# A change to a kernel

A Trainium2 kernel in raw Bass. Each change is traced through the code before it is run; then its result is given, and at the end why.

## The kernel

This version passes the check below. Parts that the changes do not touch are left out, as marked.

~~~python
from contextlib import ExitStack
import numpy as np
import concourse.bass as bass
from concourse import mybir
F32 = mybir.dt.float32
F32R = mybir.dt.float32r
F16 = mybir.dt.float16
BF16 = mybir.dt.bfloat16
I32 = mybir.dt.int32
ALU = mybir.AluOpType
ACT = mybir.ActivationFunctionType
AX = mybir.AxisListType
P = 128
# ... lines 14 to 20 stand in the diff
SLOTS = 39
LAMBDA_INIT = 0.8 - 0.6
class Names:
# ... lines 24 to 30 left out
    def sem(self, name):
        sem = self.nc.alloc_semaphore(f"{self.prefix}_{name}")
        self.sems.append(sem)
        return sem
    def sb(self, name, shape, dt):
        return self.ctx.enter_context(self.nc.sbuf_tensor(f"{self.prefix}_{name}", shape, dt))
    def ps(self, name, shape, dt):
        return self.ctx.enter_context(self.nc.psum_tensor(f"{self.prefix}_{name}", shape, dt))
def wait_apart(engine, sem, value, made):
    if not isinstance(value, int):
        value = engine.compute_val(value)
        engine.wait_ge(made, 1)
    engine.wait_ge(sem, value)
class Steps:
    def __init__(self, engine, sem, per_round):
        self.engine, self.sem, self.per_round = engine, sem, per_round
    def begin(self, g):
        self.g, self.k = g, 0
    def __call__(self, instruction, apart=None):
# ... lines 50 to 56 left out
    def end(self):
        assert self.k == self.per_round, self.k
class ExpertWeights:
    def __init__(self, nc, ctx, w):
        self.w = w
        D, E = w["router_T"].shape
        NE, H = E + 1, w["w1"].shape[2]
        NC = H // P
        nm = Names(nc, ctx, "exp")
# ... lines 66 to 69 left out
        self.router_hi = nm.sb("router_hi", [P, E], F16)
        self.router_lo = nm.sb("router_lo", [P, E], F16)
        self.rbias = nm.sb("rbias", [P, E], F32)
        self.ident_h = nm.sb("ident_h", [P, P], F16)
        self.earlier = nm.sb("earlier", [P, P], F16)
        self.ones = nm.sb("ones", [P, P], F16)
        self.region = nm.sb("region", [P, E], F32)
# ... lines 77 to 86 stand in the diff
    H = ew.up_hi.shape[3]
    NC = H // P
# ... lines 89 to 108 stand in the diff
        rstd = nm.sb("rstd", [P, NT], F32)
        shift = nm.sb("shift", [P, NT], F32)
        xn = nm.sb("xn", [P, 2, TG, P], F32)
        xh = nm.sb("xh", [P, NT, 2, P], F16)
        xT = nm.sb("xT", [P, NG, 2, GN], F16)
        logits = nm.sb("logits", [P, TB, E], F32)
        rest = nm.sb("rest", [P, TB, E], F32)
        equal = nm.sb("equal", [P, TB, E], F32)
        count = nm.sb("count", [P, TB, E], F32)
        going = nm.sb("going", [P, TB, E], F32)
        top = nm.sb("top", [P, 2, TB], F32)
        chosen = nm.sb("chosen", [P, 2, NT, E], F32)
        either = nm.sb("either", [P, NB, TB + 1, E], F16)
        base = nm.sb("base", [P, TB, E], F32)
        placed = nm.sb("placed", [P, 2, TB, E], F32)
# ... lines 124 to 127 left out
        run = nm.sb("run", [P, E], F32)
        rows = nm.sb("rows", [P, 2, NT], I32)
        gap = nm.sb("gap", [P, NT], F32)
        tgap = nm.sb("tgap", [P, NT], F32)
# ... lines 132 to 139 left out
        end = nm.sb("end", [P, 1], F32)
# ... lines 141 to 144 left out
        pad_rows = nm.sb("pad_rows", [P, 2], I32)
# ... lines 146 to 156 left out
        y_sb = nm.sb("y_sb", [P, YR, J, P], F32)
        yg = nm.sb("yg", [P, 2, TG, 2, P], F32)
        t_ps = nm.ps("t_ps", [P, 2, 2 * GN], F16)
# ... lines 160 to 170 stand in the diff
        down_split = nm.sem("down_split")
        router_split = nm.sem("router_split")
        idents = nm.sem("idents")
# ... lines 174 to 179 left out
        xn_lo = nm.sem("xn_lo")
        xT_in_psum = nm.sem("xT_in_psum")
        xT_ready = nm.sem("xT_ready")
        logits_in_psum = nm.sem("logits_in_psum")
        either_ready = nm.sem("either_ready")
        ranks_in_psum = nm.sem("ranks_in_psum")
        rows_ready = nm.sem("rows_ready")
        scattered = nm.sem("scattered")
        gap_ready = nm.sem("gap_ready")
        tgap_ready = nm.sem("tgap_ready")
        tables_ready = nm.sem("tables_ready")
        pads_ready = nm.sem("pads_ready")
        y_rows_ready = nm.sem("y_rows_ready")
        zeroed = nm.sem("zeroed")
# ... lines 194 to 215 left out
        s_done = nm.sem("s_done")
        s_added = nm.sem("s_added")
        block = ctx.enter_context(nc.Block())
# ... lines 219 to 231 stand in the diff
                    sp.dma_start(up[:, e, 1, :], w3).then_inc(up_in[e], 16)
                sp.dma_start(down[:, 0:E], w["w2"].rearrange("e (c p) d -> p e c d", p=P)).then_inc(down_in, 16)
                sp.dma_start(down[:, E], w["sw2"][0].rearrange("(c p) d -> p c d", p=P)).then_inc(down_in, 16)
            if later:
                later.load(sp)
            if first_layer:
                sp.wait_ge(zeroed, 1)
                spare = ew.xs[E * REGION:E * REGION + P * PAD]
                sp.dma_start(spare.rearrange("(p r) d -> p (r d)", p=P), ew.zeros[:]).then_inc(spare_in, 16)
            def fetch_rows(s):
# ... lines 242 to 244 left out
                sp.dma_start(xg[:, s % XR], ew.xs[bass.ds(row, SLOT)].rearrange("(j p) d -> p j d", p=P)).then_inc(row_in[s % XR], 16)
# ... lines 246 to 248 left out
            sp.wait_ge(scattered, (2 * NT + 2) * 16)
# ... lines 250 to 258 left out
        def _(pool):
            def rstd_of(g):
# ... lines 261 to 274 stand in the diff
                for t in range(TG):
                    for i in range(2):
                        nc.gpsimd.indirect_dma_start(
# ... lines 278 to 294 stand in the diff
                    pool.wait_ge(y_in_psum, s - HR + 1)
                nc.gpsimd.tensor_tensor(h_lo[:, s % HR], h[:, s % 2], h_hi[:, s % HR], ALU.subtract).then_inc(lo_ready, 1)
            for i in range(YR):
                pool.wait_ge(y_stored[i], 16 * len(range(i, SLOTS, YR)))
# ... lines 299 to 302 left out
        def _(a):
            def split_high(e):
                a.wait_ge(up_in[e], 32)
                nc.scalar.activation(ew.up_hi[:, e], up[:, e], ACT.Copy).then_inc(up_hi_done, 1)
            def normalise(g):
                a.wait_ge(shift_ready, g + 1)
                if g >= 2:
                    a.wait_ge(xn_lo, g - 1)
                for t in range(TG):
# ... lines 312 to 325 stand in the diff
                    a.wait_ge(s_g, n + 1)
# ... lines 327 to 332 stand in the diff
                    if n >= HR:
# ... lines 334 to 354 stand in the diff
                    a.wait_ge(g_ready, s + 1)
                    if s >= 2:
                        a.wait_ge(h_ready, s - 1)
                    nc.scalar.activation(act[:, s % 2], g_ps[:, s % 2], ACT.Silu).then_inc(act_ready, 1)
                if s >= 3:
# ... lines 360 to 363 left out
                    nc.scalar.activation(y_sb[:, n % YR].rearrange("p j d -> p (j d)"), o_ps[:, n % 2, 0:J * P], ACT.Copy).then_inc(y_ready, 1)
                if s < SLOTS:
                    a.wait_ge(h_ready, s + 1)
# ... lines 367 to 377 stand in the diff
                for t in range(g * TG, (g + 1) * TG):
                    last = nc.vector.bn_aggr(mv[:, t], stats[:, t])
                step(last)
                nc.vector.tensor_scalar(var[:, g * TG:(g + 1) * TG], mv[:, g * TG:(g + 1) * TG, 1], LN_EPS, None,
                                        ALU.add).then_inc(var_ready, 1)
            def shift_of(g):
                dve.wait_ge(rstd_ready, g + 1)
                tiles = slice(g * TG, (g + 1) * TG)
                nc.vector.scalar_tensor_tensor(shift[:, tiles], mv[:, tiles, 0], -1.0, rstd[:, tiles], ALU.mult,
                                               ALU.mult).then_inc(shift_ready, 1)
            def low(g):
# ... lines 389 to 417 stand in the diff
                place, spare = ew.pad_of[:, E:E + 1], ew.pad_of[:, E + 1:E + 2]
                nc.vector.tensor_tensor(one_row[:], end[:], place, ALU.add)
                step(nc.vector.tensor_scalar(end_up[:], end[:], float(PAD - 1), None, ALU.add))
                step(nc.vector.tensor_scalar(end_up[:], end_up[:], PAD.bit_length() - 1, None, ALU.logical_shift_right))
                nc.vector.tensor_tensor(pad_rows[:, 0:1], end_up[:], place, ALU.add)
# ... lines 423 to 426 left out
                nc.vector.tensor_tensor(pad_rows[:, 1:2], one_row[:], to_spare[:], ALU.add).then_inc(pads_ready, 1)
            def make_tables():
# ... lines 429 to 444 left out
            def make_y_rows():
                step(nc.vector.tensor_tensor(later_by[:], upto[:], slots_of[:], ALU.subtract))
                step(nc.vector.tensor_tensor(later_by[:], later_by[:], ew.region[:], ALU.subtract))
                step(nc.vector.tensor_tensor(shifted[:].rearrange("p k t e -> p (k t) e"), chosen[:].rearrange("p k t e -> p (k t) e"),
                                             later_by[:].unsqueeze(1).broadcast_to([P, 2 * NT, E]), ALU.mult))
# ... lines 450 to 456 stand in the diff
                dve.wait_ge(up_hi_done, n + 1)
                nc.vector.tensor_tensor(ew.up_lo[:, e], up[:, e], ew.up_hi[:, e], ALU.subtract).then_inc(up_split, 1)
            def split_down(part):
                dve.wait_ge(down_in, 32)
                step(nc.vector.tensor_copy(ew.down_hi[:, part], down[:, part]))
                nc.vector.tensor_tensor(ew.down_lo[:, part], down[:, part], ew.down_hi[:, part], ALU.subtract).then_inc(down_split, 1)
            def shared_h(g):
                for c in range(NC):
                    n = g * NC + c
                    dve.wait_ge(s_act, n + 1)
                    dve.wait_ge(s_u, n + 1)
                    if n >= 2:
                        dve.wait_ge(s_lo, n - 1)
                    nc.vector.tensor_tensor(h[:, c], act[:, c], u_ps[:, c], ALU.mult).then_inc(s_h, 1)
            def shared_low(g):
                for c in range(NC):
                    n = g * NC + c
                    dve.wait_ge(s_hi, n + 1)
                    if n >= HR:
                        dve.wait_ge(s_done, (n - HR) // NC + 1)
                    nc.vector.tensor_tensor(h_lo[:, n % HR], h[:, c], h_hi[:, n % HR], ALU.subtract).then_inc(s_lo, 1)
            def shared_add(g):
                dve.wait_ge(s_done, g + 1)
                xs = x[:, g * TG:(g + 1) * TG].rearrange("p t d -> p (t d)")
                nc.vector.scalar_tensor_tensor(xs, o_ps[:, 0], 0.5, xs, ALU.mult, ALU.add).then_inc(s_added, 1)
            def keep_gT(s):
                dve.wait_ge(gT_in_psum, s + 1)
# ... lines 484 to 534 stand in the diff
                if s + 1 < SLOTS:
                    keep_gT(s + 1)
                dve.wait_ge(act_ready, s + 1)
                dve.wait_ge(u_ready, s + 1)
# ... lines 539 to 544 stand in the diff
                dve.wait_ge(fetched[k % 2], 16 * 2 * TG * (k // 2 + 1))
                for i in range(2):
# ... lines 547 to 556 left out
        def _(pe):
            def transpose_x(g):
                pe.wait_ge(xn_lo, g + 1)
                if g >= 2:
                    pe.wait_ge(xT_ready, g - 1)
                for part in range(2):
                    for t in range(TG):
                        c0 = part * GN + t * P
                        last = nc.tensor.transpose(t_ps[:, g % 2, c0:c0 + P], xh[:, g * TG + t, part], ew.ident_h[:])
                last.then_inc(xT_in_psum, 1)
            def router_product(g):
# ... lines 568 to 588 stand in the diff
                    n = g * NC + c
                    for which, ps, done in ((0, g_ps, s_g), (1, u_ps, s_u)):
                        if n >= 2:
                            pe.wait_ge(s_act if which == 0 else s_h, n - 1)
                        cols = slice(c * P, (c + 1) * P)
# ... lines 594 to 596 left out
            def shared_down(g):
# ... lines 598 to 619 left out
            experts = {}
# ... lines 621 to 636 left out
            def expert_down(s):
# ... lines 638 to 641 left out
                for j in range(J):
                    n = 0
                    for c in range(NC):
                        cols = slice(c * SLOT + j * P, c * SLOT + (j + 1) * P)
                        for hp, wp in ((h_hi, ew.down_hi), (h_hi, ew.down_lo), (h_lo, ew.down_hi)):
                            rhs = wp[:, bass.ds(e, 1), c].rearrange("p a d -> p (a d)")
                            last = nc.tensor.matmul(o_ps[:, s % 2, j * P:(j + 1) * P], hp[:, s % HR, cols], rhs,
                                                    start=(n == 0), stop=(n == 3 * NC - 1))
# ... lines 650 to 670 stand in the diff
            pe.wait_ge(tables_ready, 1)
            pe.wait_ge(s_added, NG)
# ... lines 673 to 682 left out
            pe.wait_ge(y_ready, SLOTS)
class LaterWeights:
    def __init__(self, nc, ctx, w):
# ... lines 686 to 688 left out
        nm = Names(nc, ctx, "later")
# ... lines 690 to 701 left out
        D, QKV = w["wqkv"].shape
# ... lines 703 to 715 left out
    def load(self, sp):
        w = self.w
        sp.dma_start(self.wqkv[:], w["wqkv"]).then_inc(self.diff_in, 16)
        sp.dma_start(self.qkv_bias[:], w["qkv_bias"].broadcast_to(self.qkv_bias.shape)).then_inc(self.diff_in, 16)
        sp.dma_start(self.diff_wo[:], w["wo_T"]).then_inc(self.diff_in, 16)
        sp.dma_start(self.wo_bias[:], w["wo_bias"].broadcast_to([P, P])).then_inc(self.diff_in, 16)
# ... lines 722 to 725 left out
        sp.dma_start(self.lam_in[:], w["lam"].unsqueeze(0).broadcast_to(self.lam_in.shape)).then_inc(self.diff_in, 16)
        sp.dma_start(self.q1[:], w["fc1_q"]).then_inc(self.ffn_in, 16)
        sp.dma_start(self.s1[:], w["fc1_scales"].broadcast_to(self.s1.shape)).then_inc(self.ffn_in, 16)
        sp.dma_start(self.q2[:], w["fc2_q"].rearrange("(c p) d -> p c d", p=P)).then_inc(self.ffn_in, 16)
        sp.dma_start(self.s2[:], w["fc2_scales"].unsqueeze(0).broadcast_to(self.s2.shape)).then_inc(self.ffn_in, 16)
        sp.dma_start(self.cols[:], w["ffn1_cols"]).then_inc(self.ffn_in, 16)
        sp.dma_start(self.bias2[:], w["fc2_bias"].broadcast_to([P, P])).then_inc(self.ffn_in, 16)
# ... lines 733 to 736 left out
        sp.dma_start(self.lin_rows[:], w["rows"]).then_inc(self.lin_in, 16)
# ... lines 738 to 740 left out
def dequantized_weights(nc, ctx, later):
    F = later.q1.shape[1]
    NC = F // P
    nm = Names(nc, ctx, "deq")
# ... lines 745 to 749 left out
    with ExitStack() as inner:
# ... lines 751 to 756 left out
        def _(dve):
            dve.wait_ge(later.ffn_in, later.FFN_LOADS)
# ... lines 759 to 765 left out
            nc.vector.tensor_tensor(lo1[:], w1[:], hi1[:].bitcast(F32), ALU.subtract).then_inc(own, 1)
            nc.vector.tensor_tensor(lo2[:], w2[:], hi2[:], ALU.subtract).then_inc(own, 1)
            dve.wait_ge(own, 7)
    return dict(hi1=hi1, lo1=lo1, hi2=hi2, lo2=lo2, cols=cols, bias2=bias2)
def quantized_ffn(nc, tag, x, ident, neghalf, made, w, out_tiles=None, stored=None):
    NC = w["hi1"].shape[1] // P
    NG = x.shape[1] // TG - 1
    with ExitStack() as ctx:
        nm = Names(nc, ctx, tag)
# ... lines 775 to 825 left out
        def _(sp):
            if out_tiles is None:
                return
            for g in range(NG):
                sp.wait_ge(z_added, g + 1)
                tiles = slice(g * TG, (g + 1) * TG)
                sp.dma_start(out_tiles[:, tiles], x[:, tiles]).then_inc(stored, 16)
            sp.wait_ge(stored, 16 * NG)
        @block.gpsimd
        def _(pool):
            def scale_0(g, b):
                pool.wait_ge(var_ready, g + 1)
                nc.gpsimd.tensor_tensor(r0[:, b], var[:], neghalf[:, 0:TG], ALU.pow).then_inc(r0_ready, 1)
            def scale_1(g, b):
                pool.wait_ge(v1_ready, g + 1)
                nc.gpsimd.tensor_tensor(r1[:, b], v1[:], neghalf[:, 0:TG], ALU.pow).then_inc(r1_ready, 1)
            def add_bias(g):
                pool.wait_ge(x_kept, g + 1)
                xs = x[:, bass.ds(g * TG, TG)]
# ... lines 845 to 849 left out
            def group(g, b, is_first, prepares):
                for c in range(POOL_C):
# ... lines 852 to 854 left out
                    nc.gpsimd.tensor_tensor(y_lo[:, b, c], y[:, c], y_hi[:, b, c], ALU.subtract).then_inc(y_lo_pool, 1)
# ... lines 856 to 863 left out
        def _(a):
            def high(g, b):
                a.wait_ge(hT_copied, g + 1)
                nc.scalar.activation(hT_hi[:, b], hT[:], ACT.Copy).then_inc(hT_hi_ready, 1)
# ... lines 868 to 885 left out
        def _(dve):
            stats_step = Steps(dve, stats_own, 2)
            scales_step = Steps(dve, scales_own, 5)
            def statistics(g, b):
                stats_step.begin(g)
                for t in range(TG):
                    last = nc.vector.bn_stats(stats[:, t], x[:, g * TG + t])
                stats_step(last, made)
                for t in range(TG):
                    last = nc.vector.bn_aggr(mv[:, b, t], stats[:, t])
                stats_step(last)
                stats_step.end()
                nc.vector.tensor_scalar(var[:], mv[:, b, :, 1], LN_EPS, None, ALU.add).then_inc(var_ready, 1)
# ... lines 899 to 908 left out
            def normalise(g, b):
                dve.wait_ge(r1_ready, g + 1)
                nc.vector.tensor_tensor(r01[:, b], r0[:, b], r1[:, b], ALU.mult).then_inc(r01_ready, 1)
                dve.wait_ge(r01_ready, g + 1)
                for t in range(TG):
                    last = nc.vector.tensor_scalar(hn[:, t], x[:, g * TG + t], mv[:, b, t, 0:1], r01[:, b, t:t + 1],
                                                   ALU.subtract, ALU.mult)
                last.then_inc(hn_ready, 1)
# ... lines 917 to 925 left out
            def low(g, b):
                dve.wait_ge(hT_hi_ready, g + 1)
                nc.vector.tensor_tensor(hT_lo[:, b], hT[:], hT_hi[:, b].bitcast(F32), ALU.subtract).then_inc(hT_ready, 1)
            def add_z(g, b):
                dve.wait_ge(z_ready, g + 1)
                dve.wait_ge(x_biased, g + 1)
                xs = x[:, bass.ds(g * TG, TG)].rearrange("p t d -> p (t d)")
# ... lines 933 to 962 left out
        def _(pe):
# ... lines 964 to 1002 left out
def diff_attention(nc, tag, x, ident, neghalf, made, later):
# ... lines 1004 to 1006 left out
    S = 2 * P
    NB = (x.shape[1] - TG) // 2
# ... lines 1009 to 1018 left out
    with ExitStack() as ctx:
        nm = Names(nc, ctx, tag)
# ... lines 1021 to 1026 left out
        ident_h = nm.sb("ident_h", [P, P], F16)
# ... lines 1028 to 1122 left out
        def unit(u):
# ... lines 1124 to 1128 left out
        def _(sp):
# ... lines 1130 to 1274 left out
            def statistics(b):
                a_step.begin(b)
                for j in range(2):
                    last = nc.vector.bn_stats(stats[:, j], x[:, b * 2 + j])
                a_step(last, made)
                for j in range(2):
                    last = nc.vector.bn_aggr(mv[:, j], stats[:, j])
                a_step(last)
                a_step.end()
                nc.vector.tensor_scalar(var[:], mv[:, :, 1], LN_EPS, None, ALU.add).then_inc(var_ready, 1)
# ... lines 1285 to 1403 left out
        def _(pe):
            pe.wait_ge(prepared, 1)
            def scores(B, u, par):
# ... lines 1407 to 1418 left out
                else:
                    nc.tensor.matmul(out, ident_bf[:], mask[:].rearrange("p a b -> p (a b)"), start=True, stop=False,
                                     skip_group_check=True)
# ... lines 1422 to 1442 left out
            def values(b, pair, par):
# ... lines 1444 to 1452 left out
                for part in ((1,) if key else (1, 0)):
                    for w in (u, u + 1):
                        _, m0, n = unit(w)
# ... lines 1456 to 1568 left out
def linear_attention(nc, tag, x, ident, neghalf, made, later):
    NF = later.lin_wo.shape[1]
    CS = later.lin_c.shape[1]
    NG = x.shape[1] // TG - 1
    S = 2 * P
# ... lines 1574 to 1578 left out
    with ExitStack() as ctx:
        nm = Names(nc, ctx, tag)
        w_in, c_in, wo, cs2, b1, rows = later.lin_w, later.lin_c, later.lin_wo, later.lin_cs2, later.lin_b1, later.lin_rows
# ... lines 1582 to 1606 left out
        c_ps = nm.ps("c_ps", [P, GN], F32)
        lam_ps = nm.ps("lam_ps", [P, 2, GN], F32)
        v_ps = nm.ps("v_ps", [P, 2, GN], F32)
        o_ps = nm.ps("o_ps", [P, 2, GN], F32)
# ... lines 1611 to 1649 left out
        def _(pool):
# ... lines 1651 to 1673 left out
        def _(a):
            a.wait_ge(later.lin_in, later.LIN_LOADS)
            nc.scalar.activation(tbase[:], rows[:, 1:2], ACT.Tanh, scale=0.5).then_inc(base_ready, 1)
            def normalise(g, b):
                a.wait_ge(shift_ready, g + 1)
                if not early(g, 1):
                    a.wait_ge(xT_in_psum, g)
                for t in range(TG):
                    last = nc.scalar.activation(xn[:, t], x[:, g * TG + t], ACT.Identity, bias=shift[:, b, t:t + 1],
                                                scale=rstd[:, b, t:t + 1])
                last.then_inc(xn_ready, 1)
            def high(g, b):
                a.wait_ge(xT_in_psum, g + 1)
                nc.scalar.activation(xT_hi[:, b], tkq_ps[:], ACT.Copy).then_inc(xT_hi_ready, 1)
            def hidden(g):
                a.wait_ge(hid_in_psum, g + 1)
                nc.scalar.activation(hid[:], c_ps[0:CS], ACT.Tanh, bias=b1[:, 0:1]).then_inc(hid_ready, 1)
            def decay(g, b):
                a.wait_ge(lc_in_psum, g + 1)
                nc.scalar.activation(th[:], c_ps[:], ACT.Tanh, bias=half_b2[:, 0:1], scale=0.5).then_inc(th_ready, 1)
# ... lines 1694 to 1697 left out
                nc.scalar.activation(inside, th[:].rearrange("p (s t) -> p s t", t=S)[:, :, 1:], ACT.Identity,
                                     bias=lam_shift[:, 0:1], scale=lam_scale[:, 0:1]).then_inc(lam_raw, 1)
# ... lines 1700 to 1733 left out
        def _(dve):
# ... lines 1735 to 1737 left out
            def statistics(g, b):
                stats_step.begin(g)
                for t in range(TG):
                    last = nc.vector.bn_stats(stats[:, t], x[:, g * TG + t])
                stats_step(last, made)
                for t in range(TG):
                    last = nc.vector.bn_aggr(mv[:, b, t], stats[:, t])
                stats_step(last)
                stats_step.end()
                nc.vector.tensor_scalar(var[:], mv[:, b, :, 1], LN_EPS, None, ALU.add).then_inc(var_ready, 1)
            def shift_of(g, b):
                dve.wait_ge(rstd_ready, g + 1)
                nc.vector.scalar_tensor_tensor(shift[:, b], mv[:, b, :, 0], -1.0, rstd[:, b], ALU.mult, ALU.mult).then_inc(shift_ready, 1)
            def low(g, b):
                dve.wait_ge(xT_hi_ready, g + 1)
                nc.vector.tensor_tensor(xT_lo[:, b], tkq_ps[:], xT_hi[:, b].bitcast(F32), ALU.subtract).then_inc(xT_ready, 1)
# ... lines 1754 to 1760 left out
            dve.wait_ge(later.lin_in, later.LIN_LOADS)
# ... lines 1762 to 1769 left out
            nc.vector.tensor_scalar(half_b2[:], rows[:, 0:1], 0.5, None, ALU.mult).then_inc(prepared, 1)
# ... lines 1771 to 1791 left out
            def add_out(g, b):
                dve.wait_ge(y_used, (g + 1) * NF)
                xs = x[:, bass.ds(g * TG, TG)].rearrange("p t d -> p (t d)")
                nc.vector.tensor_tensor(xs, xs, o_ps[:, b], ALU.add).then_inc(x_added, 1)
# ... lines 1796 to 1815 left out
            dve.wait_ge(x_added, NG)
        @block.tensor
        def _(pe):
            def transpose_x(g):
                pe.wait_ge(xn_ready, g + 1)
                if not early(g, 1):
                    pe.wait_ge(kq_ready, g * 2)
                for t in range(TG):
                    last = nc.tensor.transpose(tkq_ps[:, t * P:(t + 1) * P], xn[:, t], ident[:])
                last.then_inc(xT_in_psum, 1)
# ... lines 1826 to 1829 left out
            def hidden(g, b):
# ... lines 1831 to 1833 left out
                three(c_ps[0:CS], c_hi[:], c_lo[:], b).then_inc(hid_in_psum, 1)
# ... lines 1835 to 1838 left out
            def decay(g):
                pe.wait_ge(hid_ready, g + 1)
                nc.tensor.matmul(c_ps[:], cs2[:], hid[:], start=True, stop=True).then_inc(lc_in_psum, 1)
# ... lines 1842 to 1878 left out
def build(nc, phases, x_d, const, ins, out_d):
    T = x_d.shape[0] * x_d.shape[1] // P
    with ExitStack() as ctx:
        nm = Names(nc, ctx, "all")
# ... lines 1883 to 1903 stand in the diff
                nc.vector.memset(neghalf[:], -0.5)
# ... lines 1905 to 1915 stand in the diff
            quantized_ffn(nc, "ffn0", x, ident, neghalf, made, dequantized)
        if "e" in phases:
            linear_attention(nc, "lin", x, ident, neghalf, made, later)
        if "f" in phases:
            quantized_ffn(nc, "ffn1", x, ident, neghalf, made, dequantized, out_tiles, stored)
        else:
            with nc.Block() as block:
                @block.sync
                def _(sp):
                    sp.dma_start(out_tiles, x[:, 0:T]).then_inc(stored, 16)
# ... lines 1926 to 1935 left out
    E = d["router_T"].shape[1]
# ... lines 1937 to 1970 left out
def program(nc, arrays, phases="abcdef"):
# ... lines 1972 to 1983 left out
~~~

## The check

Each version is built for the chip and then run in the instruction-level simulator with its race detector on. The run must end, and the outputs must be finite and agree with the reference within bounds. A version can fail by a data race, a semaphore race, a deadlock, NaN or inf, wrong values, a read of memory that it has not written, or a refusal by the build. The simulator fills memory that was never written with NaN and refuses most reads of bytes that still belong to an earlier tile.

## Change 1, to the kernel above

~~~diff
--- before.py
+++ after.py
@@ -14,7 +14,6 @@
 TG = 4
 GN = TG * P
 LN_EPS = 1e-5
-LOADS_OF_X = 5
 REGION = 4096 + 256
 PAD = 16
 SLOT = 256
@@ -77,10 +76,22 @@
         self.slot_row = nm.sb("slot_row", [P, SLOTS], F32)
         self.pad_of = nm.sb("pad_of", [P, E + 2], F32)
         self.zeros = nm.sb("zeros", [P, PAD * 2 * P], F16)
+        self.router = nm.sb("router", [P, E], F32)
+        self.before = nm.sb("before", [P, P], F32)
+        self.consts_in = nm.sem("consts_in")
         rows = E * REGION + P * PAD + P
         self.xs = nc.dram_tensor("exp_xs", [rows, 2 * P], F16, kind="Internal").ap()
         self.ys = nc.dram_tensor("exp_ys", [SLOTS * SLOT, P], F32, kind="Internal").ap()
-def sorted_moe(nc, tag, x, neghalf, made, ew, first_layer, x_loaded=None, later=None):
+    CONSTS = 7 * 16
+    def load_consts(self, sp):
+        w, E = self.w, self.region.shape[1]
+        sp.dma_start(self.router[:], w["router_T"]).then_inc(self.consts_in, 16)
+        sp.dma_start(self.rbias[:], w["router_bias"].broadcast_to([P, E])).then_inc(self.consts_in, 16)
+        sp.dma_start(self.before[:], w["earlier"]).then_inc(self.consts_in, 16)
+        sp.dma_start(self.region[:], w["region"].broadcast_to([P, E])).then_inc(self.consts_in, 16)
+        sp.dma_start(self.slot_row[:], w["slot_row"].broadcast_to([P, SLOTS])).then_inc(self.consts_in, 16)
+        sp.dma_start(self.pad_of[:], w["pad_of"]).then_inc(self.consts_in, 16)
+def sorted_moe(nc, tag, x, ident, neghalf, made, ew, first_layer, x_in=None, later=None):
     w = ew.w
     E = ew.router_hi.shape[1]
     NE = E + 1
@@ -89,20 +100,26 @@
     NT = x.shape[1] - TG
     NG = NT // TG
     TB = 2 * TG
-    NB = NT // TB
+    BATCHES = [(0, 1), (1, 2)] + [(g, g + 2) for g in range(2, NG, 2)]
+    NB = len(BATCHES)
     J = SLOT // P
     XR, HR, YR = 8, 4, 4
     HELD = 6
-    AHEAD = 3
+    AHEAD = 4
     LAST = -3.0e38
+    def tiles_of(b):
+        return slice(BATCHES[b][0] * TG, BATCHES[b][1] * TG)
+    def size_of(b):
+        return (BATCHES[b][1] - BATCHES[b][0]) * TG
+    def ahead_at(g):
+        return range(min(AHEAD + 2 * g, NG), min(AHEAD + 2 * g + 2, NG))
+    def batch_ending(g):
+        return next((b for b in range(NB) if BATCHES[b][1] == g + 1), None)
     with ExitStack() as ctx:
         nm = Names(nc, ctx, tag)
         if first_layer:
             up = nm.sb("up", [P, NE, 2, H], F32)
             down = nm.sb("down", [P, NE, NC, P], F32)
-            router = nm.sb("router", [P, E], F32)
-            ident = nm.sb("ident", [P, P], F32)
-            before = nm.sb("before", [P, P], F32)
         stats = nm.sb("stats", [P, NT, 6], F32)
         mv = nm.sb("mv", [P, NT, 2], F32)
         var = nm.sb("var", [P, NT], F32)
@@ -160,11 +177,10 @@
         g_ps = nm.ps("g_ps", [P, 2, 512], F32)
         u_ps = nm.ps("u_ps", [P, 2, 512], F32)
         o_ps = nm.ps("o_ps", [P, 2, 512], F32)
-        r_ps = o_ps[:, 1, 0:NT * E].rearrange("p (b t e) -> p b t e", b=NB, e=E)
+        r_ps = o_ps[:, 1, 0:NT * E].rearrange("p (t e) -> p t e", e=E)
         c_ps = o_ps[:, 1, NT * E:NT * E + 2 * (TB + 1) * E].rearrange("p (b t e) -> p b t e", b=2, e=E)
         up_in = [nm.sem(f"up_in{e}") for e in range(NE)]
         down_in = nm.sem("down_in")
-        consts_in = nm.sem("consts_in")
         up_hi_done = nm.sem("up_hi_done")
         up_split = nm.sem("up_split")
         down_hi_done = nm.sem("down_hi_done")
@@ -219,13 +235,6 @@
         @block.sync
         def _(sp):
             if first_layer:
-                sp.dma_start(router[:], w["router_T"]).then_inc(consts_in, 16)
-                sp.dma_start(ew.rbias[:], w["router_bias"].broadcast_to([P, E])).then_inc(consts_in, 16)
-                sp.dma_start(ident[:], w["ident"]).then_inc(consts_in, 16)
-                sp.dma_start(before[:], w["earlier"]).then_inc(consts_in, 16)
-                sp.dma_start(ew.region[:], w["region"].broadcast_to([P, E])).then_inc(consts_in, 16)
-                sp.dma_start(ew.slot_row[:], w["slot_row"].broadcast_to([P, SLOTS])).then_inc(consts_in, 16)
-                sp.dma_start(ew.pad_of[:], w["pad_of"]).then_inc(consts_in, 16)
                 for e in [E] + list(range(E)):
                     w1, w3 = (w["sw1"][0], w["sw3"][0]) if e == E else (w["w1"][e], w["w3"][e])
                     sp.dma_start(up[:, e, 0, :], w1).then_inc(up_in[e], 16)
@@ -261,14 +270,22 @@
                 pool.wait_ge(var_ready, g + 1)
                 nc.gpsimd.tensor_tensor(rstd[:, g * TG:(g + 1) * TG], var[:, g * TG:(g + 1) * TG], neghalf[:, 0:TG],
                                         ALU.pow).then_inc(rstd_ready, 1)
-            def scatter(b):
-                pool.wait_ge(rows_ready, b + 1)
-                pool.wait_ge(xn_lo, 2 * b + 2)
-                for t in range(b * TB, (b + 1) * TB):
+            def scatter(g):
+                batch = next(b for b in range(NB) if BATCHES[b][0] <= g < BATCHES[b][1])
+                pool.wait_ge(rows_ready, batch + 1)
+                pool.wait_ge(xn_lo, g + 1)
+                for t in range(g * TG, (g + 1) * TG):
                     for k in range(2):
                         nc.gpsimd.indirect_dma_start(
                             out=ew.xs, out_offset=bass.IndirectOffsetOnAxis(ap=rows[:, k, t:t + 1], axis=0),
                             in_=xh[:, t].rearrange("p a d -> p (a d)"), in_offset=None).then_inc(scattered, 16)
+            def pads():
+                pool.wait_ge(pads_ready, 1)
+                for k, unit in enumerate((PAD, 1)):
+                    nc.gpsimd.indirect_dma_start(
+                        out=ew.xs.rearrange("(n r) d -> n (r d)", r=unit),
+                        out_offset=bass.IndirectOffsetOnAxis(ap=pad_rows[:, k:k + 1], axis=0),
+                        in_=ew.zeros[:, 0:unit * 2 * P], in_offset=None).then_inc(scattered, 16)
             def fetch(k):
                 if k >= 2:
                     pool.wait_ge(fetch_used, k - 1)
@@ -278,17 +295,16 @@
                             out=yg[:, k % 2, t, i], out_offset=None, in_=ew.ys,
                             in_offset=bass.IndirectOffsetOnAxis(ap=y_rows[:, i, k * TG + t:k * TG + t + 1], axis=0),
                         ).then_inc(fetched[k % 2], 16)
-            for g in range(NG + 4):
-                if g < NG:
-                    rstd_of(g)
-                if g >= 5 and g % 2:
-                    scatter((g - 5) // 2)
-            pool.wait_ge(pads_ready, 1)
-            for k, unit in enumerate((PAD, 1)):
-                nc.gpsimd.indirect_dma_start(
-                    out=ew.xs.rearrange("(n r) d -> n (r d)", r=unit),
-                    out_offset=bass.IndirectOffsetOnAxis(ap=pad_rows[:, k:k + 1], axis=0),
-                    in_=ew.zeros[:, 0:unit * 2 * P], in_offset=None).then_inc(scattered, 16)
+            if first_layer:
+                nc.gpsimd.memset(ew.zeros[:].bitcast(F32), 0.0).then_inc(zeroed, 1)
+            for g in range(AHEAD):
+                rstd_of(g)
+            for g in range(NG):
+                if g == NG - 1:
+                    pads()
+                scatter(g)
+                for n in ahead_at(g):
+                    rstd_of(n)
             for s in range(SLOTS):
                 pool.wait_ge(hi_ready, s + 1)
                 if s >= HR:
@@ -312,14 +328,15 @@
                     n = g * TG + t
                     last = nc.scalar.activation(xn[:, g % 2, t], x[:, n], ACT.Identity, bias=shift[:, n:n + 1], scale=rstd[:, n:n + 1])
                 last.then_inc(xn_ready, 1)
+            def high(g):
                 a.wait_ge(xn_ready, g + 1)
                 nc.scalar.activation(xh[:, g * TG:(g + 1) * TG, 0], xn[:, g % 2], ACT.Copy).then_inc(xn_hi, 1)
             def keep_xT(g):
                 a.wait_ge(xT_in_psum, g + 1)
                 nc.scalar.activation(xT[:, g].rearrange("p a n -> p (a n)"), t_ps[:, g % 2], ACT.Copy).then_inc(xT_ready, 1)
-            def gate_tanh(b):
-                a.wait_ge(gap_ready, b + 1)
-                nc.scalar.activation(tgap[:, b * TB:(b + 1) * TB], gap[:, b * TB:(b + 1) * TB], ACT.Tanh, scale=0.5).then_inc(tgap_ready, 1)
+            def gate_tanh():
+                a.wait_ge(gap_ready, NB)
+                nc.scalar.activation(tgap[:], gap[:], ACT.Tanh, scale=0.5).then_inc(tgap_ready, 1)
             def shared_act(g):
                 for c in range(NC):
                     n = g * NC + c
@@ -327,6 +344,7 @@
                     if n >= 2:
                         a.wait_ge(s_h, n - 1)
                     nc.scalar.activation(act[:, c], g_ps[:, c], ACT.Silu).then_inc(s_act, 1)
+            def shared_high(g):
                 for c in range(NC):
                     n = g * NC + c
                     a.wait_ge(s_h, n + 1)
@@ -334,21 +352,27 @@
                         a.wait_ge(s_done, (n - HR) // NC + 1)
                     nc.scalar.activation(h_hi[:, n % HR], h[:, c], ACT.Copy).then_inc(s_hi, 1)
             order = [E] + list(range(E)) if first_layer else []
-            for g in range(NG + 1):
-                if g < NG:
-                    normalise(g)
-                if g >= 1:
-                    keep_xT(g - 1)
-                if g >= 2:
-                    shared_act(g - 2)
+            nc.scalar.activation(act[:, 0, 0:1], neghalf[:, 0:1], ACT.Silu)
+            normalise(0)
+            high(0)
+            normalise(1)
+            keep_xT(0)
+            high(1)
+            for g in range(NG + 2):
                 if order:
                     split_high(order.pop(0))
-                if g >= 4 and g % 2 == 0:
-                    gate_tanh((g - 4) // 2)
-            gate_tanh(NB - 1)
+                if g >= 2:
+                    shared_high(g - 2)
+                if g + 2 < NG:
+                    normalise(g + 2)
+                if g + 1 < NG:
+                    keep_xT(g + 1)
+                if g + 2 < NG:
+                    high(g + 2)
+                if 1 <= g <= NG:
+                    shared_act(g - 1)
             for e in order:
                 split_high(e)
-            shared_act(NG - 1)
             a.wait_ge(s_done, NG)
             for s in range(SLOTS + 3):
                 if s < SLOTS:
@@ -367,11 +391,14 @@
                     if s >= HR:
                         a.wait_ge(y_in_psum, s - HR + 1)
                     nc.scalar.activation(h_hi[:, s % HR], h[:, s % 2], ACT.Copy).then_inc(hi_ready, 1)
+            gate_tanh()
         @block.vector
         def _(dve):
             step = Steps(dve, dve_own, 0)
             step.begin(0)
             def statistics(g):
+                if x_in and g % 2 == 0:
+                    dve.wait_ge(x_in[g // 2], 16)
                 for t in range(g * TG, (g + 1) * TG):
                     last = nc.vector.bn_stats(stats[:, t], x[:, t])
                 step(last, made)
@@ -389,29 +416,31 @@
                 dve.wait_ge(xn_hi, g + 1)
                 tiles = slice(g * TG, (g + 1) * TG)
                 nc.vector.tensor_tensor(xh[:, tiles, 1], xn[:, g % 2], xh[:, tiles, 0], ALU.subtract).then_inc(xn_lo, 1)
-            def first_of_equals(k, values, tiles):
+            def first_of_equals(k, values, b):
+                n, tiles = size_of(b), tiles_of(b)
                 flat = "p t e -> p (t e)"
-                step(nc.vector.tensor_reduce(top[:, k], values[:], op=ALU.max, axis=AX.X))
-                step(nc.vector.tensor_tensor(equal[:], values[:], top[:, k].unsqueeze(2).broadcast_to([P, TB, E]), ALU.is_equal))
-                step(nc.vector.tensor_tensor_scan(count[:].rearrange(flat), going[:].rearrange(flat), equal[:].rearrange(flat),
+                step(nc.vector.tensor_reduce(top[:, k, 0:n], values[:, 0:n], op=ALU.max, axis=AX.X))
+                step(nc.vector.tensor_tensor(equal[:, 0:n], values[:, 0:n], top[:, k, 0:n].unsqueeze(2).broadcast_to([P, n, E]), ALU.is_equal))
+                step(nc.vector.tensor_tensor_scan(count[:, 0:n].rearrange(flat), going[:, 0:n].rearrange(flat), equal[:, 0:n].rearrange(flat),
                                                   0.0, ALU.mult, ALU.add))
-                step(nc.vector.scalar_tensor_tensor(chosen[:, k, tiles], count[:], 1.0, equal[:], ALU.is_equal, ALU.mult))
+                step(nc.vector.scalar_tensor_tensor(chosen[:, k, tiles], count[:, 0:n], 1.0, equal[:, 0:n], ALU.is_equal, ALU.mult))
             def route(b):
-                dve.wait_ge(logits_in_psum, 2 * b + 2)
-                step(nc.vector.tensor_tensor(logits[:], r_ps[:, b], ew.rbias[:].unsqueeze(1).broadcast_to([P, TB, E]), ALU.add))
-                tiles = slice(b * TB, (b + 1) * TB)
-                first_of_equals(0, logits, tiles)
-                step(nc.vector.scalar_tensor_tensor(rest[:], chosen[:, 0, tiles], LAST, logits[:], ALU.mult, ALU.add))
-                first_of_equals(1, rest, tiles)
-                nc.vector.tensor_tensor(either[:, b, 0:TB], chosen[:, 0, tiles], chosen[:, 1, tiles], ALU.add).then_inc(either_ready, 1)
-                nc.vector.tensor_tensor(gap[:, tiles], top[:, 0], top[:, 1], ALU.subtract).then_inc(gap_ready, 1)
+                n, tiles = size_of(b), tiles_of(b)
+                dve.wait_ge(logits_in_psum, BATCHES[b][1])
+                step(nc.vector.tensor_tensor(logits[:, 0:n], r_ps[:, tiles], ew.rbias[:].unsqueeze(1).broadcast_to([P, n, E]), ALU.add))
+                first_of_equals(0, logits, b)
+                step(nc.vector.scalar_tensor_tensor(rest[:, 0:n], chosen[:, 0, tiles], LAST, logits[:, 0:n], ALU.mult, ALU.add))
+                first_of_equals(1, rest, b)
+                nc.vector.tensor_tensor(either[:, b, 0:n], chosen[:, 0, tiles], chosen[:, 1, tiles], ALU.add).then_inc(either_ready, 1)
+                nc.vector.tensor_tensor(gap[:, tiles], top[:, 0, 0:n], top[:, 1, 0:n], ALU.subtract).then_inc(gap_ready, 1)
             def place_rows(b):
+                n, tiles = size_of(b), tiles_of(b)
                 dve.wait_ge(ranks_in_psum, b + 1)
-                step(nc.vector.tensor_tensor(base[:], c_ps[:, b % 2, 0:TB], run[:].unsqueeze(1).broadcast_to([P, TB, E]), ALU.add))
-                nc.vector.tensor_tensor(placed[:], chosen[:, :, b * TB:(b + 1) * TB], base[:].unsqueeze(1).broadcast_to([P, 2, TB, E]), ALU.mult)
-                step(nc.vector.tensor_tensor(run[:], run[:], c_ps[:, b % 2, TB], ALU.add))
+                step(nc.vector.tensor_tensor(base[:, 0:n], c_ps[:, b % 2, 0:n], run[:].unsqueeze(1).broadcast_to([P, n, E]), ALU.add))
+                nc.vector.tensor_tensor(placed[:, :, 0:n], chosen[:, :, tiles], base[:, 0:n].unsqueeze(1).broadcast_to([P, 2, n, E]), ALU.mult)
+                step(nc.vector.tensor_tensor(run[:], run[:], c_ps[:, b % 2, n], ALU.add))
                 with nc.allow_low_precision(reason="whole numbers below 2**24"):
-                    nc.vector.tensor_reduce(rows[:, :, b * TB:(b + 1) * TB], placed[:], op=ALU.add, axis=AX.X).then_inc(rows_ready, 1)
+                    nc.vector.tensor_reduce(rows[:, :, tiles], placed[:, :, 0:n], op=ALU.add, axis=AX.X).then_inc(rows_ready, 1)
             def make_pads():
                 step(nc.vector.tensor_tensor(ends[:], run[:], ew.pad_of[:, 0:E], ALU.mult))
                 step(nc.vector.tensor_reduce(end[:], ends[:], op=ALU.add, axis=AX.X))
@@ -450,7 +479,7 @@
                 step(nc.vector.tensor_reduce(shift_by[:], shifted[:], op=ALU.add, axis=AX.X))
                 nc.vector.tensor_tensor(y_rows[:], rows[:], shift_by[:], ALU.add).then_inc(y_rows_ready, 1)
             def gates():
-                dve.wait_ge(tgap_ready, NB)
+                dve.wait_ge(tgap_ready, 1)
                 nc.vector.tensor_scalar(gate[:, 0], tgap[:], 0.25, 0.25, ALU.mult, ALU.add)
                 step(nc.vector.tensor_scalar(gate[:, 1], tgap[:], -0.25, 0.25, ALU.mult, ALU.add))
             def split_low(e, n):
@@ -484,51 +513,55 @@
                 if s >= 2:
                     dve.wait_ge(u_ready, s - 1)
                 nc.vector.tensor_copy(xgT[:, s % 2].rearrange("p a n -> p (a n)"), t_ps[:, s % 2, 0:2 * SLOT]).then_inc(gT_ready, 1)
-            if x_loaded:
-                dve.wait_ge(x_loaded, 16 * LOADS_OF_X)
             nc.vector.memset(going[:, :, 1:], 1.0)
             nc.vector.memset(going[:, :, 0], 0.0)
             nc.vector.memset(all_one[:], 1.0)
-            step(nc.vector.memset(either[:, :, TB], 0.0))
-            for g in range(AHEAD):
-                statistics(g)
+            nc.vector.memset(either[:], 0.0)
             if first_layer:
-                dve.wait_ge(consts_in, 7 * 16)
-                nc.vector.memset(ew.zeros[:], 0.0).then_inc(zeroed, 1)
                 nc.vector.memset(ew.ones[:], 1.0)
-                nc.vector.tensor_copy(ew.earlier[:], before[:])
+            statistics(0)
+            if first_layer:
+                dve.wait_ge(ew.consts_in, ew.CONSTS)
+                nc.vector.tensor_copy(ew.earlier[:], ew.before[:])
                 nc.vector.tensor_copy(ew.ident_h[:], ident[:])
-                step(nc.vector.tensor_copy(ew.router_hi[:], router[:]))
-                nc.vector.tensor_tensor(ew.router_lo[:], router[:], ew.router_hi[:], ALU.subtract).then_inc(router_split, 1)
+                step(nc.vector.tensor_copy(ew.router_hi[:], ew.router[:]))
+                nc.vector.tensor_tensor(ew.router_lo[:], ew.router[:], ew.router_hi[:], ALU.subtract).then_inc(router_split, 1)
             nc.vector.tensor_copy(run[:], ew.region[:])
             shift_of(0)
+            for g in range(1, AHEAD):
+                statistics(g)
+                if g < 3:
+                    shift_of(g)
+                if g == 2:
+                    low(0)
             order = [E] + list(range(E)) if first_layer else []
-            for g in range(NG + 4):
-                if g >= 4:
-                    shared_add(g - 4)
-                if g + AHEAD < NG:
-                    statistics(g + AHEAD)
-                if g >= 3 and g % 2 and (g - 3) // 2 < NB:
-                    route((g - 3) // 2)
-                if g < NG:
-                    low(g)
-                    if g + 1 < NG:
-                        shift_of(g + 1)
-                if g >= 3 and g % 2 and (g - 3) // 2 < NB:
-                    place_rows((g - 3) // 2)
-                if first_layer and 0 <= g - 1 < NE:
-                    split_low(order[g - 1], g - 1)
+            for g in range(NG + 3):
+                b = batch_ending(g) if g < NG else None
+                if g + 1 < NG:
+                    low(g + 1)
+                if 0 <= g - 2 < NG:
+                    shared_h(g - 2)
+                if b is not None:
+                    route(b)
+                if 0 <= g - 2 < NG:
+                    shared_low(g - 2)
+                if b is not None:
+                    place_rows(b)
+                if g == NG - 1:
+                    make_pads()
+                    make_tables()
+                for n in ahead_at(g):
+                    statistics(n)
+                if g >= 3:
+                    shared_add(g - 3)
+                if g + 3 < NG:
+                    shift_of(g + 3)
+                if first_layer and g < NE:
+                    split_low(order[g], g)
                 if first_layer and g == 1:
                     split_down(slice(E, NE))
-                if 0 <= g - 2 < NG:
-                    shared_h(g - 2)
-                    shared_low(g - 2)
-                if g == NG + 2:
-                    make_pads()
-                    make_tables()
-            if first_layer:
-                split_down(slice(0, E))
-            gates()
+                if first_layer and g == NG:
+                    split_down(slice(0, E))
             make_y_rows()
             keep_gT(0)
             for s in range(SLOTS):
@@ -539,6 +572,7 @@
                 if s >= 2:
                     dve.wait_ge(lo_ready, s - 1)
                 nc.vector.tensor_tensor(h[:, s % 2], act[:, s % 2], u_ps[:, s % 2], ALU.mult).then_inc(h_ready, 1)
+            gates()
             n_added = 0
             dve.wait_ge(s_added, NG)
             for k in range(NG):
@@ -568,21 +602,22 @@
                 pe.wait_ge(xT_ready, g + 1)
                 for t in range(TG):
                     cols = slice(t * P, (t + 1) * P)
-                    out = r_ps[:, g // 2, (g % 2) * TG + t]
+                    out = r_ps[:, g * TG + t]
                     parts = [(0, ew.router_hi), (0, ew.router_lo), (1, ew.router_hi)]
                     for i, (part, r) in enumerate(parts):
                         last = nc.tensor.matmul(out, xT[:, g, part, cols], r[:], start=(i == 0), stop=(i == 2))
                 last.then_inc(logits_in_psum, 1)
             def ranks(b):
+                n = size_of(b)
                 pe.wait_ge(either_ready, b + 1)
                 flat = "p t e -> p (t e)"
                 if b >= 2:
                     pe.wait_ge(rows_ready, b - 1)
-                nc.tensor.matmul(c_ps[:, b % 2].rearrange(flat), ew.earlier[:], either[:, b].rearrange(flat),
+                nc.tensor.matmul(c_ps[:, b % 2, 0:n + 1].rearrange(flat), ew.earlier[:], either[:, b, 0:n + 1].rearrange(flat),
                                  start=True, stop=False, skip_group_check=True)
-                for d in range(1, TB + 1):
-                    last = nc.tensor.matmul(c_ps[:, b % 2, d:].rearrange(flat), ew.ones[:], either[:, b, 0:TB + 1 - d].rearrange(flat),
-                                            start=False, stop=(d == TB), skip_group_check=True)
+                for d in range(1, n + 1):
+                    last = nc.tensor.matmul(c_ps[:, b % 2, d:n + 1].rearrange(flat), ew.ones[:], either[:, b, 0:n + 1 - d].rearrange(flat),
+                                            start=False, stop=(d == n), skip_group_check=True)
                 last.then_inc(ranks_in_psum, 1)
             def shared_up(g):
                 for c in range(NC):
@@ -650,21 +685,23 @@
                             n += 1
                 last.then_inc(y_in_psum, 1)
             pe.wait_ge(router_split, 1) if first_layer else None
-            for g in range(NG + 4):
+            transpose_x(0)
+            for g in range(NG + 3):
+                b = batch_ending(g) if g < NG else None
                 if g < NG:
-                    transpose_x(g)
-                if 1 <= g <= NG:
-                    router_product(g - 1)
-                if g >= 3 and g % 2 and (g - 3) // 2 < NB:
-                    ranks((g - 3) // 2)
+                    router_product(g)
+                if g + 1 < NG:
+                    transpose_x(g + 1)
+                if g >= 3:
+                    if first_layer and g == 3:
+                        pe.wait_ge(down_split, 1)
+                    shared_down(g - 3)
+                if b is not None:
+                    ranks(b)
                 if 1 <= g <= NG:
                     if first_layer and g == 1:
                         pe.wait_ge(up_split, 1)
                     shared_up(g - 1)
-                if 3 <= g <= NG + 2:
-                    if first_layer and g == 3:
-                        pe.wait_ge(down_split, 1)
-                    shared_down(g - 3)
             if first_layer:
                 pe.wait_ge(up_split, NE)
                 pe.wait_ge(down_split, 2)
@@ -1883,21 +1920,26 @@
         x = nm.sb("x", [P, T + TG, P], F32)
         ident = nm.sb("ident", [P, P], F32)
         neghalf = nm.sb("neghalf", [P, 64], F32)
-        loaded = nm.sem("loaded")
         stored = nm.sem("stored")
         made = nm.sem("made")
         x_tiles = x_d.rearrange("b (t p) d -> p (b t) d", p=P)
         out_tiles = out_d.rearrange("b (t p) d -> p (b t) d", p=P)
         later = LaterWeights(nc, ctx, ins)
         experts = ExpertWeights(nc, ctx, ins)
+        x_in = [nm.sem(f"x_in{q}") for q in range(4)]
         with nc.Block() as block:
             @block.sync
             def _(sp):
-                sp.dma_start(ident[:], const["ident"]).then_inc(loaded, 16)
+                sp.dma_start(ident[:], const["ident"]).then_inc(experts.consts_in, 16)
                 for q in range(4):
-                    sp.dma_start(x[:, q * T // 4:(q + 1) * T // 4], x_tiles[:, q * T // 4:(q + 1) * T // 4]).then_inc(loaded, 16)
+                    tiles = slice(q * T // 4, (q + 1) * T // 4)
+                    sp.dma_start(x[:, tiles], x_tiles[:, tiles]).then_inc(x_in[q], 16)
+                    if q == 0:
+                        experts.load_consts(sp)
                 if "a" not in phases:
-                    sp.wait_ge(loaded, 16 * LOADS_OF_X)
+                    sp.wait_ge(experts.consts_in, experts.CONSTS)
+                    for q in range(4):
+                        sp.wait_ge(x_in[q], 16)
                     later.load(sp)
             @block.vector
             def _(dve):
@@ -1905,11 +1947,11 @@
                 nc.vector.memset(x[:, T:], 0.0).then_inc(made, 1)
                 dve.wait_ge(made, 1)
         if "a" in phases:
-            sorted_moe(nc, "moe0", x, neghalf, made, experts, True, loaded, later)
+            sorted_moe(nc, "moe0", x, ident, neghalf, made, experts, True, x_in, later)
         if "b" in phases:
             diff_attention(nc, "diff", x, ident, neghalf, made, later)
         if "c" in phases:
-            sorted_moe(nc, "moe1", x, neghalf, made, experts, "a" not in phases)
+            sorted_moe(nc, "moe1", x, ident, neghalf, made, experts, "a" not in phases)
         if "d" in phases or "f" in phases:
             dequantized = dequantized_weights(nc, ctx, later)
         if "d" in phases:
~~~

### Trace

1. Hunks in order.
 - Constants: `LOADS_OF_X` goes.
 - `ExpertWeights`: gains `router`, `before`, `consts_in`, `CONSTS`, `load_consts`.
 - `sorted_moe`: takes `ident` and `x_in`; uneven `BATCHES`, `AHEAD = 4`; local `router`, `ident`, `before` go.
 - PSUM: `r_ps` is indexed by tile; `c_ps` keeps its place in `o_ps` bank 1.
 - SP: the seven constant loads leave.
 - Pool: memset of `zeros`, scatter per group, `pads()` before the last scatter.
 - ACT: a Silu on one column of `act`, `high` and `shared_high` split off, `gate_tanh` once at the end.
 - DVE: variable batch sizes, new loop order, `gates()` after the slots.
 - PE: new loop order, sized `ranks`.
 - `build`: four `x_in` semaphores, `ident` counted on `consts_in`.

2. Sizes. E and T come from unseen inputs; SLOTS = 39 suits E = 8, NT = 32, so NG = 8. `BATCHES` = (0,1),(1,2),(2,4),(4,6),(6,8), NB = 5. Bank 1 holds 256 floats of `r_ps` plus 2·9·8 = 144 of `c_ps`, 400 of 512. `either` grows by 144 bytes. `router` and `before` persist at 32 + 512 bytes, while the inner `ident` of 512 bytes goes. The SBUF total cannot be formed.

3. Does anything use constants or x before they land? `consts_in` gets `ident` plus six loads, 7·16 = `CONSTS`, and DVE waits for that full total before copying `before`, `ident`, `router`. A quarter of x is 8 tiles, two groups, so `x_in[g // 2]` on even g covers g and g+1 in DVE's order. ACT reads x behind `shift_ready`, which follows DVE's wait. Each x semaphore has one DMA, so no mixed count can satisfy it.

4. `zeros` is now written by Pool. SP waits for `zeroed`. `pads()` has no such wait: can its DMA read early? `rstd_of(0)` follows the memset, and each Q7 core takes instructions in order, so `rstd_ready` 1 comes after the memset on every core. DVE waits for it in `shift_of(0)`, and `pads_ready` descends from there. The bitcast turns 4096 fp16 into 2048 fp32, all bytes covered.

5. The sized batches. For b = 0, n = 4: `logits[:, 0:4]` reads `r_ps[:, 0:4]`; the scan runs over 32 contiguous values, with `going` zero at each tile start. `ranks(0)` writes c rows 0..4 from `either[:, 0, 0:5]`. Row 4 must be zero: `memset(either[:], 0.0)` now covers every row and route writes only 0:4. Steps d = 1..4 add earlier tiles, so row 4 becomes the total that `run` adds through `c_ps[:, b % 2, n]`. For n = 8 it reduces to the old form. The first `start=True` matmul sets the bits for every column of rows 0..n, so later ones accumulate; no router group is open between them on PE.

6. Is the unstepped `either` memset settled before route writes it? `statistics(0)` issues `step(last, made)` later on the same in-order engine, and many steps follow. PE reads after `either_ready`.

7. Deadlock, prologue. DVE: statistics 0, shift 0, statistics 1, shift 1, statistics 2, shift 2, low 0, statistics 3. Pool supplies rstd 0..3 from `var_ready` alone. ACT: normalise 0, high 0, normalise 1, `keep_xT(0)`, which needs PE's transpose 0, which needs low 0, which needs high 0. All progress.

8. Trip g = 0. DVE low 1 needs high 1, done. PE router 0, transpose 1, `ranks(0)` on `either_ready` 1; DVE route 0 needs logits 1. Place 0 gives `rows_ready` 1. Statistics 4 and 5 follow; Pool scatters group 0, then rstd 4 and 5. `shift_of(3)` needs rstd 4, present. ACT normalise 2 needs shift 3 and `xn_lo` 1.

9. Trip g = 3. ACT `shared_high(1)` needs `shared_h(1)`, which needs `s_act` 4 from ACT's trip 2. DVE route 2 needs logits 4 from PE's router 3. `shared_low(1)` sits after route, and PE's `shared_down(0)` needs only group 0's lows from trip 2 plus `down_split` 1 from trip 1. Ranks 2 follows, then place 2, add 0, `shift_of(6)`, whose rstd 7 comes after scatter 1 with `rows_ready` 2. At g = 4, `shared_high(2)` needs `s_done` 1, given in trip 3. No cycle.

10. Tail. ACT's trips 8 and 9 run `shared_act(7)` and `shared_high(7)`; nine `split_high` calls are consumed by g = 8. DVE's last trip is g = 10, add 7; PE's is `shared_down(7)`. `split_down(slice(0, E))` at g = 8 brings `down_split` to 2. Pool at g = 7 waits for `pads_ready`, made after `place_rows(4)` without any need of scatter 7. Scattered total is 64 + 2 DMAs, matching `(2 * NT + 2) * 16`. Pad rows start at the region ends in `run`, past the token rows, so doing them before scatter 7 should keep them disjoint; the full row formula is left out.

11. Gates. `gate_tanh()` waits for `gap_ready` 5, reached in trip 7, and increments once; `gates()` waits for 1, after the slot loop. ACT reaches it without needing `gates()`, and `gate` feeds only the combination afterwards. `make_tables` moves to trip 7, after the last `run` update; its body is left out.

12. The warming `activation(act[:, 0, 0:1], neghalf[:, 0:1], ACT.Silu)`: `neghalf` is set in the previous Block, whose DVE waits for `made`. ACT's own wait for `xn_ready` precedes `shared_act(0)`, so the column is finished before it is overwritten.

13. Bank 1 sharing between PE and DVE. Route's read of `r_ps` precedes `either_ready`, and PE's `ranks(b)` waits for that, so route does not meet the next router product. But `place_rows(0)` reads `c_ps` after `ranks_in_psum` 1 while PE may go straight to `router_product(1)`, gated only by `xT_ready` 2, as trip 0 has no `shared_up`. The columns are disjoint, yet the Trainium skill's PSUM page makes same-bank, same-quadrant access by two engines an error. Nothing orders this pair. The old kernel also left `place_rows(0)` and `router_product(3)` unordered, though shared matmuls lay between them. If the check flags conflicts by actual overlap, this is the exposure. The values stay intact otherwise: `start=True` clears bits, not data.

14. Weighing: counts, order and batch arithmetic all close. The riskiest new access is the `c_ps` read in `place_rows(0)` beside `router_product(1)`; only disjoint columns protect its bytes, since `ranks_in_psum` orders the producer but not the next bank user. That is a possible bank conflict rather than an address overlap. The forecast is a pass, with a PSUM bank conflict as the main alternative.

Verdict before the run: it passes the check (chance of passing: 66 in 100).

### Result

The version failed with a data race.

~~~text
PsumBankConflict: PSUM bank conflict (core 0): DVE READ(moe0_o_ps) and the earlier PE WRITE(moe0_o_ps) both use PSUM bank 7, partitions 0-31, and nothing orders them: the earlier instruction is PE instruction #45 and engine DVE is only synchronized with PE instructions through #33.
Prior Instruction I-2775 :  PE Matmult out=[dt.float32@moe0_o_ps_set+568:[[1024, 128], [1, 8]]] in=[dt.float16@exp_router_hi_set:[[8, 128], [1, 8]], dt.float16@moe0_xT_set+1920:[[8192, 128], [1, 128]]] start_tensor_calc=False stop_tensor_calc=True tile_size=(128, 128) tile_position=(0, 0)  update:S[moe0_logits_in_psum]++1
Current Instruction I-1963 : DVE TensorTensor wait:S[moe0_ranks_in_psum]>=1 out=[dt.float32@moe0_base_set:[[64, 128], [1, 32]]] in=[dt.float32@moe0_o_ps_set+768:[[1024, 128], [1, 32]], dt.float32@moe0_run_set:[[8, 128], [0, 4], [1, 8]]] op=AluOpType.add  update:S[moe0_dve_own]++1
~~~

## Trying a fix

Step 13 found it: `place_rows(0)`, the DVE read at 768 waiting `moe0_ranks_in_psum` 1, meets `router_product(1)`, whose last tile writes at 568, both in bank 7. PE must wait for `rows_ready` of each batch just ended before the next router product.

~~~diff
--- before.py
+++ after.py
@@ -690,4 +690,6 @@
                 b = batch_ending(g) if g < NG else None
                 if g < NG:
+                    if g >= 1 and batch_ending(g - 1) is not None:
+                        pe.wait_ge(rows_ready, batch_ending(g - 1) + 1)
                     router_product(g)
                 if g + 1 < NG:
~~~

`rows_ready` follows both `c_ps` reads, so every next router product now starts after them; batches 1, 2 and 3 are covered too. The DVE's place in trip g needs only PE work up to trip g, hence no cycle. No space or count changes. The remaining risk is a second fault that this early stop hid, likely in the left-out waits or the moved `pads()`. Chance of passing: 72 in 100.

The patched version passed the check.

The pass confirms that the added wait on `rows_ready` orders the reads in `place_rows` before the next router product in that bank; the patched version was not run on a chip. The patch cures the fault. It gives up any overlap of `router_product` with the `place_rows` before it. The printed code shows no other place to mend, and the change's hunks were not tested one by one.

## Why change 1 failed

The rule that decides is in the Trainium skill's PSUM page and is enforced by the check: two engines may not access one bank and quadrant unordered, disjoint columns included. Before the change waits of PE stood between `ranks(0)` and `router_product(3)` for increments that came after `place_rows(0)` in DVE's order. With two chunks a group, as step 9 counts, `shared_up(2)` waited for `s_h` 4 from `shared_h(1)` in DVE's trip 3. Then `transpose_x(4)` waited for `low(4)` in trip 4. On a chip an overlap raises `PSUM_COLLISION` and mostly spoils the data read (not run).

The trace in hindsight. Step 13 found the exact pair and quoted the right rule, then made the verdict depend on "if the check flags conflicts by actual overlap". Step 14 called it "a possible bank conflict rather than an address overlap" and forecast a pass. The check's list names a data race but not a bank conflict; the result counts this conflict as a data race, and the step had already written "Nothing orders this pair". With the rule it quoted, that sentence decided the case. "The values stay intact otherwise" does not help either, since the same page reports wrong reads on collision.

Step 13 also erred in saying the old kernel left `place_rows(0)` and `router_product(3)` unordered. There `transpose_x(g)` came before `router_product(g - 1)`, so trip 4 waited for `xn_lo` 5 first. The shared matmuls that the step mentions carried the `s_h` wait as well. The change put `router_product(g)` ahead of `transpose_x(g + 1)` and `low(g + 1)` ahead of `place_rows(b)`, which removed the first protection. It also moved `shared_h(g - 2)` ahead of `place_rows(b)`, and no `shared_up` stands between `ranks(0)` and `router_product(1)`, so the second was gone too. Following the `xn_lo` and `s_h` chains in both versions would have shown it before the run.

To carry over. When a change reorders PE work that shares a PSUM bank and quadrant with DVE reads, find for each PE write and each DVE read there the wait, direct or through other engines, that puts one after the other, disjoint columns included. If none exists, forecast the conflict.
